# A change to a kernel

A Trainium2 kernel in raw Bass for eight cores. Each change is traced through the code before it is run; then its result is given, and at the end why.

## The inputs

The reference program's inputs, by name, type and shape, before any split over the cores:

~~~text
x: float32 [16, 256, 512]
ctx_2048: float32 [16, 256, 512]
mask_SxS2_bc0: bool [256, 256]
mask_BxS2_bk0: bool [16, 256]
L0_attn_Wqkv_w: float32 [576, 512]
L0_attn_Wqkv_b: float32 [576]
L0_attn_out_w: float32 [512, 512]
L0_attn_out_b: float32 [512]
L0_xattn_Wq: float32 [512, 512]
L0_xattn_bq: float32 [512]
L0_xattn_Wk: float32 [128, 512]
L0_xattn_bk: float32 [128]
L0_xattn_Wv: float32 [128, 512]
L0_xattn_bv: float32 [128]
L0_xattn_Wo: float32 [512, 512]
L0_xattn_bo: float32 [512]
L0_ffn_W0: float32 [2048, 512]
L0_ffn_bias0: float32 [2048]
L0_ffn_W1: float32 [512, 2048]
L0_ffn_bias1: float32 [512]
~~~

## The kernel

This version passes the check below. Parts that the changes do not touch are left out, as marked.

~~~python
from contextlib import ExitStack
import concourse.bass as bass
from concourse import mybir
ALU = mybir.AluOpType
ACT = mybir.ActivationFunctionType
AX = mybir.AxisListType
F32 = mybir.dt.float32
F32R = mybir.dt.float32r
BF16 = mybir.dt.bfloat16
F16 = mybir.dt.float16
U32 = mybir.dt.uint32
U8 = mybir.dt.uint8
I32 = mybir.dt.int32
CORES = 8
B = 16 // CORES
P = 128
D = 512
DC = D // P
S = 256
NT = S // P
# ... lines 21 to 23 left out
TT = TOK // P
BIG = 1e30
# ... lines 26 to 38 stand in the diff
        self.HD = head_dim
        self.NB = P // head_dim
        self.NH = self.NB * DC
# ... lines 42 to 47 stand in the diff
            width = P * (qt + 1) if causal else S
            n = 512 // width
# ... lines 50 to 52 left out
        for qt in range(NT):
            key_tiles = range(qt + 1) if causal else range(NT)
            for half in range(halves):
                blocks = [halves * j + half for j in range(4)]
                for kt in key_tiles:
                    first, last = (half, kt) == (0, 0), (half, kt) == (halves - 1, key_tiles[-1])
                    self.groups.append((qt, half, blocks, kt, first, last))
# ... lines 60 to 130 stand in the diff
shift_turn S0.0, max_unit S0.6-7, v_project S1, max_unit S0.8-9, q_project S1.0, max_unit S0.10, score_unit S0.0, max_unit S0.11,
score_unit S0.1-2, v_turn S1, shift_turn S0.1, score_unit S0.3, q_project S1.1, values_group S0.0, score_unit S0.4-7, max_unit S1.0,
# ... lines 133 to 158 left out
    for step in text.replace("\n", " ").split(","):
# ... lines 160 to 173 left out
def build(nc, a, out):
    SELF, CROSS = Attention("self", 32, True), Attention("cross", 16, False)
    with ExitStack() as es:
        def sb(stack, name, shape, dt):
            return stack.enter_context(nc.sbuf_tensor(name, shape, dt))
        def pb(stack, name, shape, dt=F32):
            return stack.enter_context(nc.psum_tensor(name, shape, dt))
        def sem(name):
            return es.enter_context(nc.semaphore(name))
        ident = sb(es, "ident", [P, P], F32)
# ... lines 184 to 194 stand in the diff
        with ExitStack() as early:
            probs = sb(early, "probs", [P, 2, 4, 512], F32)
# ... lines 197 to 200 left out
        recip = sb(es, "recip", [P, 512], F32)
        inverses = sb(es, "inverses", [P, 2, 16], F32)
        heads = sb(es, "heads", [P, 512], F32)
# ... lines 204 to 210 stand in the diff
        padc_words = sb(es, "padc_words", [P, B * NT // 4], U32)
        padc_f = sb(es, "padc_f", [P, B * NT], F32)
        bias0 = sb(es, "bias0", [P, FC], F32)
        for A in (SELF, CROSS):
# ... lines 215 to 226 left out
        CROSS.mask_q0 = sb(es, "cross_mask_q0", [P, NT, S], BF16)
        CROSS.mask_k0 = sb(es, "cross_mask_k0", [P, NT, S], BF16)
# ... lines 229 to 237 stand in the diff
            SELF.wkv = [sb(early, f"self_wkv{n}", [P, DC, P + SELF.VD], F32R) for n in range(2)]
            CROSS.wkv = [sb(early, f"cross_wkv{n}", [P, DC, P + CROSS.VD], F32R) for n in range(2)]
# ... lines 240 to 245 left out
        w1r = [[sb(es, f"w1r{slot}{n}", [P, 4, D], F32R) for n in range(2)] for slot in range(2)]
        operands = 8 * D + 8 * (P + SELF.VD) + 8 * (P + CROSS.VD) + 8 * DC * S + CROSS.NB * S
# ... lines 248 to 260 stand in the diff
            proj = [pb(early, f"proj{n}", [P, 512]) for n in range(2)]
# ... lines 262 to 264 left out
            sums_ps = pb(early, "sums_ps", [P, 512])
        even_ps, odd_ps = heads_ps, sums_ps
# ... lines 267 to 273 stand in the diff
            A.shift_rows = nc.dram_tensor(f"{A.name}_shift_rows", [B, NT, A.NH, P], F32, kind="Internal").ap()
            A.w = {k: a[f"{A.name}_{k}"] for k in ("wq", "wkv", "wo", "bq", "bk", "bv", "bo")}
        x_loaded = [[sem(f"x_loaded{m}{t}") for t in range(NT)] for m in range(B)]
        self_biases_in, cross_biases_in, masks_in, ffn_biases_in = (
            sem("self_biases_in"), sem("cross_biases_in"), sem("masks_in"), sem("ffn_biases_in"))
# ... lines 279 to 292 stand in the diff
            A.k_lo, A.kb_ready, A.v_ready, A.v_done, A.v_use_ready = (sem(f"{A.name}_{n}") for n in (
# ... lines 294 to 300 left out
            A.q_spilled, A.k_stacked = ([sem(f"{A.name}_{n}{m}") for m in range(B)] for n in ("q_spilled", "k_stacked"))
# ... lines 302 to 308 stand in the diff
        def score_bank(A, m, u):
# ... lines 310 to 324 left out
        SELF.wkv_chunk, SELF.wq_chunk, CROSS.wkv_chunk, SELF.wo_chunk, CROSS.wq_chunk, CROSS.wo_chunk = 0, 2, 3, 6, 9, 11
# ... lines 326 to 358 left out
        def _(sp):
# ... lines 360 to 387 left out
            def spill_q(A, m):
                sp.wait_ge(A.q_lo, DC * (m + 1))
                for part in range(2):
                    for t in range(NT):
                        sp.dma_start(A.q_rows[m, part, t], q_parts[m][part][:, :, t * P:(t + 1) * P].bitcast(F32)).then_inc(A.q_spilled[m], 16)
# ... lines 393 to 401 stand in the diff
            def spill_k(A, m):
                sp.wait_ge(A.k_lo, m + 1)
                for part in range(2):
                    sp.dma_start(A.k_rows[m, part], A.k_parts[part][:, :].bitcast(F32)).then_inc(k_spilled[m], 16)
# ... lines 406 to 412 stand in the diff
                    sp.dma_start(A.k_stack[m][row * A.HD:(row + 1) * A.HD, :, :].bitcast(F32), of).then_inc(A.k_stacked[m], 16)
# ... lines 414 to 448 stand in the diff
                sp.wait_ge(out_ready[t % 2], t // 2 + 1)
                sp.dma_start(out[t // NT, t % NT * P:(t % NT + 1) * P, :], x_keep[:, t // NT, t % NT, :]).then_inc(stored, 16)
            sp.wait_ge(stored, 16 * TT)
        @block.gpsimd
        def _(pool):
# ... lines 454 to 469 left out
            pool.affine_select(out=SELF.mask_q0[:, :, :], in_=SELF.mask_q0[:, :, :], compare_op=ALU.is_ge, fill=-BIG, base=0,
# ... lines 471 to 482 stand in the diff
                pool.tensor_tensor(low, staged(n), high.bitcast(F32), ALU.subtract).then_inc(split_lo_pool, 1)
            def bias_residual(A, m, t):
                if m == 0 and t == 0:
# ... lines 486 to 505 stand in the diff
                pool.wait_ge(padf_set, m + 1)
                pool.tensor_tensor(mask_q[m][:, :, :], CROSS.mask_q0[:, :, :], spread(pad_f[:, :], NT), ALU.add).then_inc(mask_q_ready, 1)
            def k_spread(A, m):
                pool.wait_ge(A.k_hi, m + 1)
                if m:
                    pool.wait_ge(A.max_ready, A.NU * m)
                else:
# ... lines 513 to 519 stand in the diff
                pool.wait_ge(e_ready, t + 1)
                pool.tensor_tensor(x_keep[:, t // NT, t % NT, :], x_keep[:, t // NT, t % NT, :], e16[:, t, :], ALU.add).then_inc(out_ready[0], 1)
        @block.scalar
        def _(act):
            probs_group = [0]
            probs_read = {}
            def split_high(n):
# ... lines 527 to 566 left out
            def shift_copy(A, m, t):
# ... lines 568 to 571 left out
            def exponential(A, m, u):
                place = probs_group[0] % 2
# ... lines 574 to 580 stand in the diff
                act.activation(probs[:, place, u % 4, :], score_bank(A, m, u)[1][:, :], ACT.Exp, bias=pad, scale=A.scale).then_inc(A.exp_done, 1)
# ... lines 582 to 606 stand in the diff
                    act.wait_ge(A.o_ready, NT * m + t)
# ... lines 608 to 610 left out
            def ffn_turned(t):
# ... lines 612 to 614 left out
            def gelu(n):
                f, t0, t1 = FFN_STEPS[n]
                cols = slice(t0 * P, t1 * P)
# ... lines 618 to 621 left out
                if n >= 2:
# ... lines 623 to 629 stand in the diff
        def _(dve):
            def split_low(n):
                high, low = chunks[n][1]
                dve.wait_ge(split_hi, n + 1)
                dve.tensor_tensor(low, staged(n), high.bitcast(F32), ALU.subtract).then_inc(split_lo_dve, 1)
# ... lines 635 to 691 stand in the diff
                                  xt[m][0][:, :, t * P:(t + 1) * P].bitcast(F32), ALU.subtract).then_inc(A.xt_lo, 1)
            def q_low(A, m, half):
# ... lines 694 to 736 left out
            def shifts(A, m, t):
                dve.wait_ge(A.max_done, A.NU * m + A.max_units_of_tile[t])
                if m:
# ... lines 740 to 774 stand in the diff
                                  ht[0][:, :, :].rearrange("p c q -> p (c q)").bitcast(F32), ALU.subtract).then_inc(A.ht_lo, 1)
            def add_residual(A, m, t):
# ... lines 777 to 779 left out
            def hidden(n):
                f, t0, t1 = FFN_STEPS[n]
                cols = slice(t0 * P, t1 * P)
                if n == 0:
                    dve.wait_ge(CROSS.pv_done, CROSS.NG * B)
                dve.wait_ge(gelu_done, n + 1)
# ... lines 786 to 794 stand in the diff
            dve.wait_ge(ffn_biases_in, 32)
# ... lines 796 to 802 left out
        def _(pe):
# ... lines 804 to 888 left out
            def score_unit(A, m, u):
                qt, half, blocks, kt, first, last = A.groups[u // 4]
# ... lines 891 to 901 stand in the diff
                    pe.wait_ge(A.shift_stacked[m][qt], 16)
# ... lines 903 to 909 stand in the diff
                mm.then_inc(A.score_ready, 1)
                freed[name] = (A.exp_done, A.NU * m + u + 1)
            groups = [0]
            def values_group(A, m, k):
                qt, half, blocks, kt, first, last = A.groups[k]
                pe.wait_ge(A.exp_done, A.NU * m + 4 * (k + 1))
                if k == 0:
                    pe.wait_ge(A.v_use_ready, (1 if A.causal else 2) * (m + 1))
# ... lines 918 to 924 stand in the diff
                    products = ((even_ps, odd_ps)[half], lambda g: A.v_use[m][:, kt, g, :]),
                    first, last = kt == 0, kt == NT - 1
                for out_ps, w_of in products:
                    for j, g in enumerate(blocks):
                        mm = pe.matmul(out_ps[32 * j:32 * j + 32, :], w_of(g), probs[:, groups[0] % 2, j, :],
# ... lines 930 to 1016 left out
        own = {n: v[B * c:B * (c + 1)] for n, v in split.items()}
# ... lines 1018 to 1025 left out
~~~

## The check

Each version is built for the chip and then run in the instruction-level simulator with its race detector on. The run must end, and the outputs must be finite and agree with the reference within bounds. A version can fail by a data race, a semaphore race, a deadlock, NaN or inf, wrong values, a read of memory that it has not written, or a refusal by the build. The simulator fills memory that was never written with NaN and refuses most reads of bytes that still belong to an earlier tile. The race detector takes semaphore waits and drains, with what follows from them, as order. Queue order serves between TensorE's matmuls and transposes, except in the row-tile case below; on another engine it does not order a compute instruction's write after an earlier compute instruction's read, whatever the distance. It also counts as data races, when nothing orders them, two engines on one PSUM bank and 32-partition quadrant, reads included; two matmuls from different row tiles of one tiling mode into one bank and quadrant; and two Pool instructions in which different Q7 cores both read or both write the same 16 partitions, the cores being counted from each operand's start partition. A wait on an engine's compute instruction covers its earlier compute instructions. Most reads of SBUF or PSUM bytes last written under another tensor's name are refused, padding included.

## Change 1, to the kernel above

~~~diff
--- before.py
+++ after.py
@@ -26,13 +26,12 @@
 SHIFT_MAX = 1e29
 FLOOR = 3e38
 EPS = 1e-5
-SHIFT_ROW = 96
-STACK = 97
 SPLIT_CHUNKS = FC // 4 * 3
 FFN_STEPS = [(f, NT * m, NT * (m + 1)) for m in range(B) for f in range(SPLIT_CHUNKS)] + [(f, 0, TT) for f in range(SPLIT_CHUNKS, FC)]
 NSTEPS = len(FFN_STEPS)
 WARM_UP = 28
 LAG = 2
+FFN_NORMS = [(0, 0, 1), (1, 0), (1, 1)]
 class Attention:
     def __init__(self, name, head_dim, causal):
         self.name = name
@@ -42,6 +41,7 @@
         self.causal = causal
         self.KB = 1 if causal else self.NB
         self.VD = head_dim * self.KB
+        self.shift_row, self.stack = 3 * head_dim, 3 * head_dim + 1
         self.scale = float(head_dim) ** -0.5
         self.max_units = []
         for qt in range(NT):
@@ -60,71 +60,52 @@
         self.NG = len(self.groups)
         self.NU = 4 * self.NG
         assert self.NU == len(self.max_units)
-        self.by_dma = lambda m, t: not causal and m == 0
-        self.copies = lambda m, t: sum(1 if self.by_dma(*divmod(k, NT)) else 2 for k in range(NT * m + t + 1))
         self.groups_of_tile = [sum(g[0] <= t for g in self.groups) for t in range(NT)]
         self.max_units_of_tile = [sum(u[0] <= t for u in self.max_units) for t in range(NT)]
 def spread(ap, times):
     return ap.unsqueeze(1).broadcast_to([ap.shape[0], times, ap.shape[1]])
-def inverse_root(dve, var, n, tiles, sem, base):
-    r, a, h = tiles
-    dve.tensor_scalar(h, var, EPS, None, ALU.add).then_inc(sem, 1)
-    dve.wait_ge(sem, base + 1)
-    dve.tensor_scalar(a.bitcast(I32), h.bitcast(I32), 1, None, ALU.arith_shift_right).then_inc(sem, 1)
-    dve.wait_ge(sem, base + 2)
-    dve.tensor_scalar(r.bitcast(I32), a.bitcast(I32), -1, 0x5F3759DF, ALU.mult, ALU.add)
-    dve.tensor_scalar(h, h, -0.5, None, ALU.mult).then_inc(sem, 1)
-    for k in range(3):
-        start = base + 3 + (n + 1) * k
-        dve.wait_ge(sem, start)
-        for t in range(n):
-            dve.scalar_tensor_tensor(out=a[:, t:t + 1], in0=r[:, t:t + 1], scalar=h[:, t:t + 1], in1=r[:, t:t + 1], op0=ALU.mult, op1=ALU.mult).then_inc(sem, 1)
-        dve.wait_ge(sem, start + n)
-        dve.scalar_tensor_tensor(out=r, in0=a, scalar=1.5, in1=r, op0=ALU.add, op1=ALU.mult).then_inc(sem, 1)
 SYNC_ORDER = """
 load_x 0, load_chunk 0-1, load_x 1, load_chunk 2-3, load_biases C, load_biases S, load_chunk 4, spill_q S0, load_chunk 5, stack_k S0,
 spill_shift S0.0, stack_q S0.0, stack_shift S0.0, load_chunk 6, stack_q S0.1, stack_k S1, load_chunk 7, spill_shift S0.1, stack_shift S0.1,
-load_chunk 8, load_pad 0, spill_q S1, load_chunk 9, load_pad 1, stack_q S1.0, spill_shift S1.0, spill_k C0, stack_shift S1.0, load_chunk 10,
-stack_q S1.1, stack_k C0, spill_shift S1.1, load_chunk 11, stack_shift S1.1, spill_q C0, spill_shift C0.0, stack_q C0.0, stack_shift C0.0,
-spill_shift C0.1, stack_q C0.1, gather_sums C0.0, stack_shift C0.1, spill_k C1, spill_inverses C0.0, stack_k C1, load_chunk 12,
-spread_inverses C0.0, load_ffn_biases, spill_q C1, load_chunk 13, spill_shift C1.0, stack_q C1.0, stack_shift C1.0, gather_sums C0.1,
-spill_inverses C0.1, stack_q C1.1, spread_inverses C0.1, spill_shift C1.1, stack_shift C1.1, load_chunk 14-27
+load_chunk 8, load_pad 0, spill_q S1, load_chunk 9, load_pad 1, stack_q S1.0, spill_shift S1.0, spill_k C0, stack_shift S1.0,
+load_chunk 10, stack_q S1.1, stack_k C0, spill_shift S1.1, load_chunk 11, stack_shift S1.1, spill_q C0, spill_shift C0.0, stack_q C0.0,
+stack_shift C0.0, spill_shift C0.1, stack_q C0.1, stack_shift C0.1, spill_k C1, stack_k C1, load_chunk 12, load_ffn_biases, spill_q C1,
+load_chunk 13, spill_shift C1.0, stack_q C1.0, stack_shift C1.0, stack_q C1.1, spill_shift C1.1, stack_shift C1.1, load_chunk 14-27
 """
 POOL_ORDER = """
-split_low 3, bias_residual S0.0, split_low 4-5, bias_residual S0.1, split_low 6-8, bias_residual S1.0, query_mask 0, split_low 9,
-k_spread C0, clear_stack 0, bias_residual S1.1, clear_stack 1, query_mask 1, k_spread C1, split_low 10, normalise C0.0, head_low C0.0,
-split_low 11, bias_residual C0.0, normalise C0.1, bias_residual C0.1, head_low C0.1, split_low 12-15, bias_residual C1.0, split_low 16,
-bias_residual C1.1, split_low 17-27
+root S0, set_ones 0-1, split_low 3, bias_residual S0.0, root S1, split_low 4-5, bias_residual S0.1, split_low 6-8, bias_residual S1.0,
+query_mask 0, split_low 9, root C0, k_spread C0, bias_residual S1.1, query_mask 1, root C1, k_spread C1, split_low 10, head_low C0.0,
+split_low 11, bias_residual C0.0, bias_residual C0.1, ffn_root 0.0.1, head_low C0.1, split_low 12-15, bias_residual C1.0, ffn_root 1.0,
+split_low 16, bias_residual C1.1, ffn_root 1.1, split_low 17-27
 """
 SCALAR_ORDER = """
 split_high 0-1, turned_high S0.0-1, split_high 2, k_high S0, v_bias S0, q_high S0.0-1, split_high 3-4, turned_high S1.0-1, shift_copy S0.0,
-k_high S1, split_high 5, v_bias S1, q_high S1.0, exponential S0.0-2, shift_copy S0.1, exponential S0.3, split_high 6-7, exponential S0.4-10,
-head_high S0.0, exponential S0.11, q_high S1.1, split_high 8, head_high S0.1, k_high C0, split_high 9, shift_copy S1.0, v_bias C0,
-exponential S1.0-2, turned_high C0.0, exponential S1.3, turned_high C0.1, shift_copy S1.1, q_high C0.0, exponential S1.4-7, q_high C0.1,
-exponential S1.8, head_high S1.0, exponential S1.9-11, shift_copy C0.0, head_high S1.1, exponential C0.0-1, k_high C1, exponential C0.2-9,
-v_bias C1, exponential C0.10-15, turned_high C1.0-1, split_high 10, shift_copy C0.1, split_high 11, take_heads C0.0, q_high C1.0-1,
-exponential C0.16-23, head_high C0.0, exponential C0.24-30, shift_copy C1.0, exponential C0.31, take_heads C0.1, exponential C1.0-9,
-head_high C0.1, exponential C1.10-11, shift_copy C1.1, split_high 12, exponential C1.12-13, split_high 13, exponential C1.14-19,
-split_high 14, odd_lanes C1.0, exponential C1.20-23, split_high 15, exponential C1.24-28, split_high 16, exponential C1.29-31,
-ffn_turned 0-1, head_high C1.0, split_high 17, odd_lanes C1.1, gelu 0, split_high 18, gelu 1-3, split_high 19, gelu 4, head_high C1.1,
-split_high 20, gelu 5, split_high 21, gelu 6-7, split_high 22, gelu 8-9, ffn_turned 2-3, gelu 10-11, split_high 23, gelu 12-14,
-split_high 24, gelu 15-17, split_high 25, gelu 18, split_high 26, gelu 19-25, split_high 27, gelu 26-27
+k_high S1, split_high 5, v_bias S1, q_high S1.0, exponential S0.0-2, shift_copy S0.1, exponential S0.3, split_high 6-7,
+exponential S0.4-10, head_high S0.0, exponential S0.11, q_high S1.1, split_high 8, head_high S0.1, k_high C0, split_high 9,
+shift_copy S1.0, v_bias C0, exponential S1.0-2, turned_high C0.0, exponential S1.3, turned_high C0.1, shift_copy S1.1, q_high C0.0,
+exponential S1.4-7, q_high C0.1, exponential S1.8, head_high S1.0, exponential S1.9-11, shift_copy C0.0, head_high S1.1,
+exponential C0.0-1, k_high C1, exponential C0.2-9, v_bias C1, exponential C0.10-15, turned_high C1.0-1, split_high 10, shift_copy C0.1,
+split_high 11, q_high C1.0-1, exponential C0.16-23, head_high C0.0, exponential C0.24-30, shift_copy C1.0, exponential C0.31,
+exponential C1.0-9, head_high C0.1, exponential C1.10-11, shift_copy C1.1, split_high 12, exponential C1.12-13, split_high 13,
+exponential C1.14-19, split_high 14, exponential C1.20-23, split_high 15, exponential C1.24-28, split_high 16, exponential C1.29-31,
+ffn_turned 0-1, head_high C1.0, split_high 17, gelu 0, split_high 18, gelu 1-3, split_high 19, gelu 4, head_high C1.1, split_high 20,
+gelu 5, split_high 21, gelu 6-7, split_high 22, gelu 8-9, ffn_turned 2-3, gelu 10-11, split_high 23, gelu 12-14, split_high 24, gelu 15-17,
+split_high 25, gelu 18, split_high 26, gelu 19-25, split_high 27, gelu 26-27
 """
 VECTOR_ORDER = """
 norm_stats S0, set_idents, norm_apply S0, split_low 0-1, turned_low S0.0-1, set_masks, split_low 2, k_low S0, k_spread S0, v_for_use S0,
 norm_stats S1, q_low S0.0, max_scan S0.0, q_low S0.1, max_scan S0.1, norm_apply S1, max_scan S0.2-3, turned_low S1.0-1, max_scan S0.4,
-shifts S0.0, max_scan S0.5-7, k_low S1, max_scan S0.8-9, k_spread S1, max_scan S0.10-11, shifts S0.1, v_for_use S1, invert S0.0.0-1,
-normalise S0.0, max_scan S1.0-1, q_low S1.0-1, max_scan S1.2, head_low S0.0, invert S0.1.0-1, add_residual S0.0, normalise S0.1,
-max_scan S1.3, head_low S0.1, max_scan S1.4-5, shifts S1.0, k_low C0, add_residual S0.1, norm_stats C0, max_scan S1.6-9, norm_apply C0,
-max_scan S1.10, v_for_use C0, turned_low C0.0, max_scan S1.11, turned_low C0.1, shifts S1.1, invert S1.0.0-1, normalise S1.0, q_low C0.0,
-max_scan C0.0-11, q_low C0.1, max_scan C0.12-13, head_low S1.0, max_scan C0.14-15, shifts C0.0, invert S1.1.0, max_scan C0.16, invert S1.1.1,
-max_scan C0.17, normalise S1.1, max_scan C0.18-19, add_residual S1.0, head_low S1.1, max_scan C0.20, k_low C1, max_scan C0.21,
-add_residual S1.1, max_scan C0.22-26, norm_stats C1, max_scan C0.27-29, norm_apply C1, v_for_use C1, max_scan C0.30-31, shifts C0.1,
-turned_low C1.0-1, even_lanes C0.0, q_low C1.0, invert_rows C0.0, max_scan C1.0-9, q_low C1.1, max_scan C1.10-16, shifts C1.0,
-max_scan C1.17-19, even_lanes C0.1, max_scan C1.20, add_residual C0.0, invert_rows C0.1, max_scan C1.21-31, shifts C1.1, add_residual C0.1,
-ffn_norm 0.0.1, even_lanes C1.0, invert C1.0.0-1, normalise C1.0, head_low C1.0, even_lanes C1.1, hidden 0, invert C1.1.0, hidden 1,
-invert C1.1.1, hidden 2-3, normalise C1.1, add_residual C1.0, hidden 4, head_low C1.1, ffn_norm 1.0, add_residual C1.1, hidden 5-7,
-ffn_norm 1.1, hidden 8-27
+shifts S0.0, max_scan S0.5-7, k_low S1, max_scan S0.8-9, k_spread S1, max_scan S0.10-11, shifts S0.1, v_for_use S1, invert S0.0,
+normalise S0.0, max_scan S1.0-1, q_low S1.0-1, max_scan S1.2, head_low S0.0, invert S0.1, add_residual S0.0, normalise S0.1, max_scan S1.3,
+head_low S0.1, max_scan S1.4-5, shifts S1.0, k_low C0, add_residual S0.1, norm_stats C0, max_scan S1.6-9, norm_apply C0, max_scan S1.10,
+v_for_use C0, turned_low C0.0, max_scan S1.11, turned_low C0.1, shifts S1.1, invert S1.0, normalise S1.0, q_low C0.0, max_scan C0.0-11,
+q_low C0.1, max_scan C0.12-13, head_low S1.0, max_scan C0.14-15, shifts C0.0, invert S1.1, max_scan C0.16, max_scan C0.17, normalise S1.1,
+max_scan C0.18-19, add_residual S1.0, head_low S1.1, max_scan C0.20, k_low C1, max_scan C0.21, add_residual S1.1, max_scan C0.22-26,
+norm_stats C1, max_scan C0.27-29, norm_apply C1, v_for_use C1, max_scan C0.30-31, shifts C0.1, turned_low C1.0-1, invert C0.0,
+normalise C0.0, q_low C1.0, max_scan C1.0-9, q_low C1.1, max_scan C1.10-16, shifts C1.0, max_scan C1.17-19, invert C0.1, normalise C0.1,
+max_scan C1.20, add_residual C0.0, max_scan C1.21-31, shifts C1.1, add_residual C0.1, ffn_stats 0.0.1, ffn_norm 0.0.1, invert C1.0,
+normalise C1.0, head_low C1.0, invert C1.1, normalise C1.1, hidden 0, hidden 1, hidden 2-3, add_residual C1.0, hidden 4, head_low C1.1,
+ffn_stats 1.0, ffn_norm 1.0, add_residual C1.1, hidden 5-7, ffn_stats 1.1, ffn_norm 1.1, hidden 8-27
 """
 TENSOR_ORDER = """
 turn S0.0-1, k_project S0, v_project S0, v_turn S0, q_project S0.0-1, max_unit S0.0-3, turn S1.0-1, max_unit S0.4-5, k_project S1,
@@ -184,11 +165,11 @@
         ident16 = sb(es, "ident16", [P, P], BF16)
         ident_h = sb(es, "ident_h", [P, P], F16)
         x_keep = sb(es, "x_keep", [P, B, NT, D], F32)
-        stats = sb(es, "stats", [P, NT, 6], F32)
-        mv = sb(es, "mv", [P, NT, 2], F32)
-        square = sb(es, "square", [P, NT], F32)
-        half_var = sb(es, "half_var", [P, NT], F32)
-        rstd = sb(es, "rstd", [P, NT], F32)
+        stats = sb(es, "stats", [P, B, NT, 6], F32)
+        mv = sb(es, "mv", [P, B, NT, 2], F32)
+        var_eps = sb(es, "var_eps", [P, B, NT], F32)
+        rstd = sb(es, "rstd", [P, B, NT], F32)
+        minus_half = sb(es, "minus_half", [P, NT], F32)
         gate = sb(es, "gate", [P, 6], F32)
         stage = sb(es, "stage", [P, 2, 1024], F32)
         RING = 4
@@ -204,7 +185,6 @@
         ht = [sb(es, f"ht{n}", [P, DC, P], F32R) for n in range(2)]
         wo = [sb(es, f"wo{n}", [P, DC, D], F32R) for n in range(2)]
         ones_v = sb(es, "ones_v", [P, 2, 32], F32)
-        lane_half = sb(es, "lane_half", [P, 2], F32)
         mask_words = sb(es, "mask_words", [P, 2, NT, S // 4], U32)
         pad_words = sb(es, "pad_words", [P, S // 4], U32)
         pad_f = sb(es, "pad_f", [P, S], F32)
@@ -229,9 +209,9 @@
         with ExitStack() as early:
             SELF.mask_q0 = sb(early, "self_mask_q0", [P, NT, S], BF16)
             SELF.mask_k0 = sb(early, "self_mask_k0", [P, NT, S], BF16)
-            SELF.k_stack = [sb(early, f"self_k_stack{m}", [STACK, SELF.KB, S], F32R) for m in range(B)]
-        sums = sb(es, "sums", [P, 2, 512], F32)
-        k_stack1 = sb(es, "cross_k_stack1", [STACK, CROSS.KB, S], F32R)
+            SELF.k_stack = [sb(early, f"self_k_stack{m}", [SELF.stack, SELF.KB, S], F32R) for m in range(B)]
+        turned = sb(es, "turned", [P, 2 * 512 + 16], F32)
+        k_stack1 = sb(es, "cross_k_stack1", [P // 2, CROSS.KB, S], F32R)
         bias1 = SELF.bo
         with ExitStack() as early:
             wq = [sb(early, f"wq{n}", [P, DC, D], F32R) for n in range(2)]
@@ -248,13 +228,13 @@
         sb(es, "rest_of_operands", [P, operands - 4 * 4096], F32)
         with ExitStack() as early:
             x_norm = sb(early, "x_norm", [P, NT, D], F32)
-            CROSS.k_stack = [sb(early, "cross_k_stack0", [STACK, CROSS.KB, S], F32R), k_stack1]
+            CROSS.k_stack = [sb(early, "cross_k_stack0", [P // 2, CROSS.KB, S], F32R), k_stack1]
         xn16 = sb(es, "xn16", [P, TT, D], F16)
         xf = sb(es, "xf", [P, DC, TOK], F32R)
         with ExitStack() as early:
-            SELF.q_stack = [sb(early, f"self_q_stack{m}", [STACK, NT, SELF.NH, P], F32R) for m in range(B)]
+            SELF.q_stack = [sb(early, f"self_q_stack{m}", [SELF.stack, NT, SELF.NH, P], F32R) for m in range(B)]
         with ExitStack() as early:
-            CROSS.q_stack = [sb(early, "cross_q_stack", [STACK, NT, CROSS.NH, P], F32R)] * B
+            CROSS.q_stack = [sb(early, "cross_q_stack", [CROSS.stack, NT, CROSS.NH, P], F32R)] * B
         w0r.append([sb(es, f"w0r2{n}", [P, DC, 512], F32R) for n in range(2)])
         w1r.append([sb(es, f"w1r2{n}", [P, 4, D], F32R) for n in range(2)])
         with ExitStack() as early:
@@ -267,7 +247,6 @@
         turn_ps = [pb(es, f"ffn_turn{n}", [P, 2 * D], F16) for n in range(2)]
         up_ps = [pb(es, f"up{n}", [P, TOK]) for n in range(2)]
         down_ps = [pb(es, f"down{n}", [P, D]) for n in range(TT)]
-        inverse_rows = nc.dram_tensor("inverse_rows", [B, NT, 4, 2, 512], F32, kind="Internal").ap()
         for A in (SELF, CROSS):
             A.q_rows = nc.dram_tensor(f"{A.name}_q_rows", [B, 2, NT, P, DC, P], F32, kind="Internal").ap()
             A.k_rows = nc.dram_tensor(f"{A.name}_k_rows", [B, 2, P, S], F32, kind="Internal").ap()
@@ -279,14 +258,14 @@
         first_in, chunk_in = [sem(f"first_in{n}") for n in range(3)], [sem(f"chunk_in{n}") for n in range(2)]
         split_hi, split_lo_dve, split_lo_pool = sem("split_hi"), sem("split_lo_dve"), sem("split_lo_pool")
         ident_set, masks_set, consts_set, stacks_set = sem("ident_set"), sem("masks_set"), sem("consts_set"), sem("stacks_set")
-        ones_set = sem("ones_set")
+        halves_set = sem("halves_set")
         pad_loaded, padf_set, mask_q_ready = [sem(f"pad_loaded{m}") for m in range(B)], sem("padf_set"), sem("mask_q_ready")
-        odd_copied, mixed, swapped = sem("odd_copied"), sem("mixed"), sem("swapped")
-        sums_copied, inverted = sem("sums_copied"), sem("inverted")
-        sums_in, inverses_out, inverses_in = ([sem(f"{n}{k}") for k in range(NT)] for n in ("sums_in", "inverses_out", "inverses_in"))
+        divided = sem("divided")
         for A in (SELF, CROSS):
             A.ln_step, A.xn_ready, A.t_ready, A.xt_hi, A.xt_lo = (sem(f"{A.name}_{n}") for n in (
                 "ln_step", "xn_ready", "t_ready", "xt_hi", "xt_lo"))
+            A.eps_added, A.rooted = sem(f"{A.name}_eps_added"), sem(f"{A.name}_rooted")
+            A.turned_back, A.sums_turned = sem(f"{A.name}_turned_back"), sem(f"{A.name}_sums_turned")
             A.q_ready, A.q_hi, A.q_lo, A.k_ready, A.k_hi = (sem(f"{A.name}_{n}") for n in (
                 "q_ready", "q_hi", "q_lo", "k_ready", "k_hi"))
             A.v_turned = sem(f"{A.name}_v_turned")
@@ -302,7 +281,7 @@
             A.q_stacked, A.shift_spilled, A.shift_stacked = (
                 [[sem(f"{A.name}_{n}{m}{t}") for t in range(NT)] for m in range(B)] for n in ("q_stacked", "shift_spilled", "shift_stacked"))
         k_spilled = [sem(f"k_spilled{m}") for m in range(B)]
-        ffn_ln, ffn_xn_ready, ffn_t_ready, ffn_xt_ready = sem("ffn_ln"), sem("ffn_xn_ready"), sem("ffn_t_ready"), sem("ffn_xt_ready")
+        ffn_ln, ffn_eps_added, ffn_rooted, ffn_xn_ready, ffn_t_ready, ffn_xt_ready = sem("ffn_ln"), sem("ffn_eps_added"), sem("ffn_rooted"), sem("ffn_xn_ready"), sem("ffn_t_ready"), sem("ffn_xt_ready")
         up_ready, gelu_done, hid_ready, used = sem("up_ready"), sem("gelu_done"), sem("hid_ready"), sem("used")
         e_ready, out_ready, stored = sem("e_ready"), [sem("out_ready0"), sem("out_ready1")], sem("stored")
         block = es.enter_context(nc.Block())
@@ -393,9 +372,10 @@
             def stack_q(A, m, t):
                 sp.wait_ge(A.q_spilled[m], 16 * 2 * NT)
                 if not A.causal:
-                    sp.wait_ge(stacks_set, 3 + t)
                     if m:
                         sp.wait_ge(A.score_ready, A.NU * (m - 1) + 4 * A.groups_of_tile[t])
+                    else:
+                        sp.wait_ge(SELF.score_ready, SELF.NU * (t + 1))
                 for part, row in ((0, 0), (1, 1), (0, 2)):
                     sp.dma_start(A.q_stack[m][row * A.HD:(row + 1) * A.HD, t, :, :].rearrange("d (g c) q -> d g (c q)", c=DC).bitcast(F32),
                                  A.q_rows[m, part, t].rearrange("(g d) c q -> d g (c q)", d=A.HD)).then_inc(A.q_stacked[m][t], 16)
@@ -406,7 +386,7 @@
             def stack_k(A, m):
                 sp.wait_ge(A.k_lo, m + 1)
                 if not A.causal:
-                    sp.wait_ge(stacks_set, 2)
+                    sp.wait_ge(stacks_set, m + 1)
                     sp.wait_ge(k_spilled[m], 16 * 2)
                 for part, row in ((0, 0), (0, 1), (1, 2)):
                     of = A.k_parts[part][0:A.HD, :].unsqueeze(1).bitcast(F32) if A.causal else A.k_rows[m, part].rearrange("(g d) s -> d g s", d=A.HD)
@@ -414,35 +394,15 @@
             def spill_shift(A, m, t):
                 sp.wait_ge(A.shift_t_done, NT * m + t + 1)
                 sp.dma_start(A.shift_rows[m, t], A.shift_t[:, t, :].bitcast(F32)).then_inc(A.shift_spilled[m][t], 16)
-            def gather_sums(A, m, t):
-                k = NT * m + t
-                sp.wait_ge(sums_copied, 2 * (k + 1))
-                if k:
-                    sp.wait_ge(inverses_out[k - 1], 32)
-                for h in range(2):
-                    sp.dma_start(inverses[:, h, :], sums[A.HD * (1 - h):P:32, h, :]).then_inc(sums_in[k], 16)
-            def spill_inverses(A, m, t):
-                k = NT * m + t
-                sp.wait_ge(inverted, k + 1)
-                for h in range(2):
-                    sp.dma_start(inverse_rows[m, t, :, h].rearrange("j (p n) -> j p n", n=16), inverses[:, h, :]).then_inc(inverses_out[k], 16)
-            def spread_inverses(A, m, t):
-                k = NT * m + t
-                sp.wait_ge(inverses_out[k], 32)
-                if k:
-                    sp.wait_ge(A.heads_ready, k)
-                else:
-                    sp.wait_ge(SELF.heads_ready, NT * B)
-                sp.dma_start(recip[:, :], inverse_rows[m, t].rearrange("j h n -> (j h) n").unsqueeze(1).broadcast_to([A.NB, A.HD, 512])).then_inc(inverses_in[k], 16)
             def stack_shift(A, m, t):
                 sp.wait_ge(A.shift_spilled[m][t], 16)
                 if not A.causal:
-                    sp.wait_ge(stacks_set, 3 + t)
                     if m:
                         sp.wait_ge(A.score_ready, A.NU * (m - 1) + 4 * A.groups_of_tile[t])
-                sp.dma_start(A.q_stack[m][SHIFT_ROW:STACK, t, :, :].bitcast(F32), A.shift_rows[m, t:t + 1]).then_inc(A.shift_stacked[m][t], 16)
-            do = dict(load_x=load_x, load_chunk=load_chunk, load_biases=load_biases, load_ffn_biases=load_ffn_biases, load_pad=load_pad, spill_q=spill_q, stack_q=stack_q, spill_k=spill_k, stack_k=stack_k, spill_shift=spill_shift, stack_shift=stack_shift,
-                      gather_sums=gather_sums, spill_inverses=spill_inverses, spread_inverses=spread_inverses)
+                    else:
+                        sp.wait_ge(SELF.score_ready, SELF.NU * (t + 1))
+                sp.dma_start(A.q_stack[m][A.shift_row:A.stack, t, :, :].bitcast(F32), A.shift_rows[m, t:t + 1]).then_inc(A.shift_stacked[m][t], 16)
+            do = dict(load_x=load_x, load_chunk=load_chunk, load_biases=load_biases, load_ffn_biases=load_ffn_biases, load_pad=load_pad, spill_q=spill_q, stack_q=stack_q, spill_k=spill_k, stack_k=stack_k, spill_shift=spill_shift, stack_shift=stack_shift)
             for step, args in steps(SYNC_ORDER, SELF, CROSS):
                 do[step](*args)
             for t in range(TT):
@@ -471,12 +431,22 @@
                                pattern=[[P, NT], [-1, S]], channel_multiplier=1).then_inc(masks_set, 1)
             pool.affine_select(out=SELF.mask_k0[:, :, :], in_=SELF.mask_k0[:, :, :], compare_op=ALU.is_ge, fill=-BIG, base=0,
                                pattern=[[-P, NT], [1, S]], channel_multiplier=-1).then_inc(masks_set, 1)
-            for m in range(B):
-                pool.memset(CROSS.k_stack[m][0:SHIFT_ROW, :, :].bitcast(F32), 0.0).then_inc(stacks_set, 1)
-            pool.wait_ge(stacks_set, 2)
-            for m in range(B):
-                pool.memset(CROSS.k_stack[m][SHIFT_ROW:STACK, :, :].bitcast(F32), 1.0).then_inc(ones_set, 1)
-            pool.wait_ge(ones_set, B)
+            pool.memset(minus_half[:, :], -0.5).then_inc(halves_set, 1)
+            def set_ones(m):
+                pool.memset(CROSS.k_stack[m][:, :, :].bitcast(F32), 1.0).then_inc(stacks_set, 1)
+            def root(A, m):
+                pool.wait_ge(halves_set, 1)
+                pool.wait_ge(A.ln_step, 2 * NT * (m + 1))
+                roots(m, range(NT), A.eps_added, A.rooted, m + 1)
+            def ffn_root(m, *tiles):
+                k = FFN_NORMS.index((m, *tiles))
+                pool.wait_ge(ffn_ln, 2 * sum(len(n) - 1 for n in FFN_NORMS[:k + 1]))
+                roots(m, tiles, ffn_eps_added, ffn_rooted, k + 1)
+            def roots(m, tiles, eps_added, rooted, count):
+                cols = slice(tiles[0], tiles[-1] + 1)
+                pool.tensor_scalar(var_eps[:, m, cols], mv[:, m, cols, 1], EPS, None, ALU.add).then_inc(eps_added, 1)
+                pool.wait_ge(eps_added, count)
+                pool.tensor_tensor(rstd[:, m, cols], var_eps[:, m, cols], minus_half[:, cols], ALU.pow).then_inc(rooted, 1)
             def split_low(n):
                 high, low = chunks[n][1]
                 pool.wait_ge(split_hi, n + 1)
@@ -486,20 +456,13 @@
                     pool.wait_ge(self_biases_in if A.causal else cross_biases_in, 64)
                 pool.wait_ge(A.xn_ready, NT * m + t + 1)
                 pool.tensor_tensor(x_keep[:, m, t, :], x_keep[:, m, t, :], A.bo[:, :], ALU.add).then_inc(A.res_biased, 1)
-            def normalise(A, m, t):
-                pool.wait_ge(inverses_in[NT * m + t], 16)
-                pool.wait_ge(mixed, NT * m + t + 1)
-                pool.tensor_tensor(heads[:, :], heads[:, :], recip[:, :], ALU.mult).then_inc(A.heads_ready, 1)
             def head_low(A, m, t):
                 pool.wait_ge(A.ht_hi, NT * m + t + 1)
                 pool.tensor_tensor(ht[1][:, :, :].rearrange("p c q -> p (c q)"), heads[:, :],
                                    ht[0][:, :, :].rearrange("p c q -> p (c q)").bitcast(F32), ALU.subtract).then_inc(A.ht_lo, 1)
-            def clear_stack(t):
-                pool.wait_ge(SELF.score_ready, SELF.NU * (t + 1))
-                pool.memset(CROSS.q_stack[0][:, t, :, :].bitcast(F32), 0.0).then_inc(stacks_set, 1)
             def query_mask(m):
                 pool.wait_ge(pad_loaded[m], 16)
-                pool.wait_ge(consts_set, 13)
+                pool.wait_ge(consts_set, 12)
                 if m:
                     pool.wait_ge(mask_q_ready, m)
                 pool.tensor_scalar(pad_f[:, :], pad_words[:, :].bitcast(U8), -BIG, None, ALU.mult).then_inc(padf_set, 1)
@@ -513,7 +476,7 @@
                     pool.wait_ge(SELF.max_ready, SELF.NU * B)
                 for g in range(A.NB):
                     pool.tensor_scalar(A.k_blocks[m][:, g, :], A.k_parts[0][:, :].bitcast(F32), A.block_mask[:, g:g + 1], None, ALU.mult).then_inc(A.kb_ready, 1)
-            do = dict(split_low=split_low, query_mask=query_mask, k_spread=k_spread, bias_residual=bias_residual, clear_stack=clear_stack, normalise=normalise, head_low=head_low)
+            do = dict(split_low=split_low, set_ones=set_ones, root=root, ffn_root=ffn_root, query_mask=query_mask, k_spread=k_spread, bias_residual=bias_residual, head_low=head_low)
             for step, args in steps(POOL_ORDER, SELF, CROSS):
                 do[step](*args)
             for t in range(0, TT, 2):
@@ -574,7 +537,7 @@
                 if u % 4 == 0 and place in probs_read:
                     act.wait_ge(*probs_read[place])
                 if u == 0 and not A.causal and m == 0:
-                    act.wait_ge(consts_set, 13)
+                    act.wait_ge(consts_set, 12)
                 act.wait_ge(A.score_ready, A.NU * m + u + 1)
                 kt = A.groups[u // 4][3]
                 pad = 0.0 if A.causal else padc_f[:, m * NT + kt:m * NT + kt + 1]
@@ -582,25 +545,6 @@
                 if u % 4 == 3:
                     probs_read[place] = (A.pv_done, A.NG * m + u // 4 + 1)
                     probs_group[0] += 1
-            def take_heads(A, m, t):
-                k = NT * m + t
-                act.wait_ge(A.pv_done, A.NG * m + A.groups_of_tile[t])
-                if k:
-                    act.wait_ge(sums_in[k - 1], 32)
-                    act.wait_ge(A.ht_lo, k)
-                else:
-                    act.wait_ge(SELF.ht_lo, NT * B)
-                act.activation(sums[:, 0, :], even_ps[:, :], ACT.Copy).then_inc(sums_copied, 1)
-                act.activation(sums[:, 1, :], odd_ps[:, :], ACT.Copy).then_inc(sums_copied, 1)
-                act.activation(heads[:, :], odd_ps[:, :], ACT.Copy, scale=lane_half[:, 1:2]).then_inc(odd_copied, 1)
-            def odd_lanes(A, m, t):
-                act.wait_ge(A.pv_done, A.NG * m + A.groups_of_tile[t])
-                if NT * m + t:
-                    act.wait_ge(A.ht_lo, NT * m + t)
-                else:
-                    act.wait_ge(SELF.ht_lo, NT * B)
-                for h, to in ((1, heads[:, :]), (0, recip[:, :])):
-                    act.activation(to, odd_ps[:, :], ACT.Copy, scale=lane_half[:, h:h + 1]).then_inc(odd_copied, 1)
             def head_high(A, m, t):
                 act.wait_ge(A.heads_ready, NT * m + t + 1)
                 if NT * m + t:
@@ -623,7 +567,7 @@
                     act.wait_ge(hid_ready, n - 1)
                 act.activation(h16[:, n % 2, cols], up_ps[n % 2][:, cols], ACT.Gelu, bias=bias0[:, f:f + 1]).then_inc(gelu_done, 1)
             do = dict(split_high=split_high, turned_high=turned_high, q_high=q_high, k_high=k_high, v_bias=v_bias, shift_copy=shift_copy, exponential=exponential,
-                      take_heads=take_heads, odd_lanes=odd_lanes, head_high=head_high, ffn_turned=ffn_turned, gelu=gelu)
+                      head_high=head_high, ffn_turned=ffn_turned, gelu=gelu)
             for step, args in steps(SCALAR_ORDER, SELF, CROSS):
                 do[step](*args)
         @block.vector
@@ -635,57 +579,49 @@
             for m in range(B):
                 dve.memset(SELF.v_use[m][:, :, :, :], 0.0).then_inc(consts_set, 1)
                 dve.memset(CROSS.v_use[m][:, :, :, :], 1.0).then_inc(consts_set, 1)
-                dve.memset(SELF.k_stack[m][SHIFT_ROW:STACK, :, :].bitcast(F32), 1.0).then_inc(consts_set, 1)
+                dve.memset(SELF.k_stack[m][SELF.shift_row:SELF.stack, :, :].bitcast(F32), 1.0).then_inc(consts_set, 1)
             dve.memset(ones_v[:, :, :], 1.0).then_inc(consts_set, 1)
             def set_idents():
                 dve.wait_ge(ident_set, 8)
                 dve.tensor_copy(ident16[:, :], ident[:, :]).then_inc(consts_set, 1)
                 dve.tensor_copy(ident_h[:, :], ident[:, :]).then_inc(consts_set, 1)
             def set_masks():
-                dve.wait_ge(ident_set, 8)
-                dve.tensor_reduce(lane_half[:, :], CROSS.block_mask[:, :].rearrange("p (j h) -> p h j", h=2), AX.X, ALU.add).then_inc(consts_set, 1)
                 dve.wait_ge(masks_in, 48)
                 dve.tensor_scalar(CROSS.mask_q0[:, :, :], mask_words[:, 0].bitcast(U8), -BIG, None, ALU.mult).then_inc(consts_set, 1)
                 dve.tensor_scalar(CROSS.mask_k0[:, :, :], mask_words[:, 1].bitcast(U8), -BIG, None, ALU.mult).then_inc(consts_set, 1)
                 dve.tensor_scalar(padc_f[:, :], padc_words[:, :].bitcast(U8), -BIG, None, ALU.mult).then_inc(consts_set, 1)
-                dve.wait_ge(consts_set, 13)
-            statistics_read = [None]
-            def statistics(rows, tiles, arrived, step, base):
+                dve.wait_ge(consts_set, 12)
+            def statistics(m, tiles, arrived, step, base):
                 for t, rows_in in zip(tiles, arrived):
                     dve.wait_ge(*rows_in)
-                    dve.bn_stats(stats[:, t, :], rows[:, t, :]).then_inc(step, 1)
-                n, cols = len(tiles), slice(tiles[0], tiles[-1] + 1)
-                dve.wait_ge(step, base + n)
-                if statistics_read[0]:
-                    dve.wait_ge(*statistics_read[0])
+                    dve.bn_stats(stats[:, m, t, :], x_keep[:, m, t, :]).then_inc(step, 1)
+                dve.wait_ge(step, base + len(tiles))
                 dve.memset(gate[:, 4:5], 0.0)
                 for t in tiles:
-                    dve.bn_aggr(mv[:, t, :], stats[:, t, :]).then_inc(step, 1)
-                dve.wait_ge(step, base + 2 * n)
-                inverse_root(dve, mv[:, cols, 1], n, (rstd[:, cols], square[:, cols], half_var[:, cols]), step, base + 2 * n)
+                    dve.bn_aggr(mv[:, m, t, :], stats[:, m, t, :]).then_inc(step, 1)
             def norm_stats(A, m):
+                if not A.causal:
+                    dve.wait_ge(SELF.xn_ready, NT * (m + 1))
                 arrived = [(x_loaded[m][t], 16) if A.causal else (SELF.o_done, NT * m + t + 1) for t in range(NT)]
-                statistics(x_keep[:, m], range(NT), arrived, A.ln_step, (5 * NT + 6) * m)
+                statistics(m, range(NT), arrived, A.ln_step, 2 * NT * m)
             def norm_apply(A, m):
-                dve.wait_ge(A.ln_step, (5 * NT + 6) * (m + 1))
+                dve.wait_ge(A.rooted, m + 1)
                 if m:
                     dve.wait_ge(A.t_ready, NT * m)
                 elif not A.causal:
                     dve.wait_ge(SELF.t_ready, NT * B)
                 for t in range(NT):
-                    dve.tensor_scalar(x_norm[:, t, :], x_keep[:, m, t, :], mv[:, t, 0:1], rstd[:, t:t + 1], ALU.subtract, ALU.mult).then_inc(A.xn_ready, 1)
-                statistics_read[0] = (A.xn_ready, NT * (m + 1))
-            ffn_signals = [0]
+                    dve.tensor_scalar(x_norm[:, t, :], x_keep[:, m, t, :], mv[:, m, t, 0:1], rstd[:, m, t:t + 1], ALU.subtract, ALU.mult).then_inc(A.xn_ready, 1)
+            def ffn_stats(m, *tiles):
+                k = FFN_NORMS.index((m, *tiles))
+                dve.wait_ge(CROSS.xn_ready, NT * (m + 1))
+                arrived = [(CROSS.o_done, NT * m + t + 1) for t in tiles]
+                statistics(m, tiles, arrived, ffn_ln, 2 * sum(len(n) - 1 for n in FFN_NORMS[:k]))
             def ffn_norm(m, *tiles):
-                last = NT * m + tiles[-1] + 1
-                arrived = [(CROSS.o_done, NT * m + t + 1) for t in tiles]
-                statistics(x_keep[:, m], tiles, arrived, ffn_ln, ffn_signals[0])
-                ffn_signals[0] += 5 * len(tiles) + 6
-                dve.wait_ge(ffn_ln, ffn_signals[0])
+                dve.wait_ge(ffn_rooted, FFN_NORMS.index((m, *tiles)) + 1)
                 dve.wait_ge(CROSS.t_ready, NT * B)
                 for t in tiles:
-                    dve.tensor_scalar(xn16[:, NT * m + t, :], x_keep[:, m, t, :], mv[:, t, 0:1], rstd[:, t:t + 1], ALU.subtract, ALU.mult).then_inc(ffn_xn_ready, 1)
-                statistics_read[0] = (ffn_xn_ready, last)
+                    dve.tensor_scalar(xn16[:, NT * m + t, :], x_keep[:, m, t, :], mv[:, m, t, 0:1], rstd[:, m, t:t + 1], ALU.subtract, ALU.mult).then_inc(ffn_xn_ready, 1)
             def turned_low(A, m, t):
                 dve.wait_ge(A.xt_hi, NT * m + t + 1)
                 dve.tensor_tensor(xt[m][1][:, :, t * P:(t + 1) * P], proj[t][:, :].rearrange("p (c q) -> p c q", c=DC),
@@ -740,35 +676,46 @@
                     dve.wait_ge(A.shift_t_ready, NT * (m - 1) + t + 1)
                 dve.tensor_scalar(A.shift[:, t, :].rearrange("p (g c) -> p g c", c=DC), A.row_max[:, t, :, :], -1.0, SHIFT_MAX,
                                   ALU.mult, ALU.min).then_inc(A.shift_ready, 1)
-            def even_lanes(A, m, t):
-                wanted = ((0, heads[:, :]),) if A.by_dma(m, t) else ((0, heads[:, :]), (1, recip[:, :]))
-                dve.wait_ge(odd_copied, A.copies(m, t))
-                for h, to in wanted:
-                    dve.scalar_tensor_tensor(out=to, in0=even_ps[:, :], scalar=lane_half[:, h:h + 1], in1=to, op0=ALU.mult, op1=ALU.add).then_inc(mixed, 1)
-            def invert_rows(A, m, t):
-                dve.wait_ge(sums_in[NT * m + t], 32)
-                dve.reciprocal(inverses[:, :, :], inverses[:, :, :]).then_inc(inverted, 1)
-            def invert(A, m, t, part):
+            def invert(A, m, t):
+                k = NT * m + t
+                dve.wait_ge(A.pv_done, A.NG * m + A.groups_of_tile[t])
                 if A.causal:
-                    dve.wait_ge(A.pv_done, A.NG * m + A.groups_of_tile[t])
-                    if NT * m + t:
-                        dve.wait_ge(A.heads_ready, NT * m + t)
+                    if k:
+                        dve.wait_ge(A.heads_ready, k)
+                    dve.transpose(recip[:, :], sums_ps[:, :]).then_inc(A.sums_turned, 1)
+                    dve.wait_ge(A.sums_turned, k + 1)
+                    dve.reciprocal(inverses[:, 0, :], recip[:, :].rearrange("p (n b) -> p n b", b=32)[:, :, 0]).then_inc(A.recip_done, 1)
+                    dve.wait_ge(A.recip_done, k + 1)
+                    dve.transpose(recip[:, :].rearrange("p (n b) -> p n b", b=32), inverses[:, 0, :].unsqueeze(2).broadcast_to([P, 16, 32])).then_inc(A.turned_back, 1)
                 else:
-                    dve.wait_ge(mixed, A.copies(m, t))
-                of = sums_ps if A.causal else recip
-                cols = slice(part * 256, (part + 1) * 256)
-                dve.reciprocal(recip[:, cols], of[:, cols]).then_inc(A.recip_done, 1)
+                    if k:
+                        dve.wait_ge(divided, 2 * k)
+                    else:
+                        dve.wait_ge(SELF.ht_lo, NT * B)
+                    dve.transpose(turned[:, 0:512], even_ps[:, :]).then_inc(A.sums_turned, 1)
+                    dve.transpose(turned[:, 528:1040], odd_ps[:, :]).then_inc(A.sums_turned, 1)
+                    dve.wait_ge(A.sums_turned, 2 * (k + 1))
+                    dve.reciprocal(inverses[:, :, :], turned[:, 16:1040].rearrange("p (h n b) -> p h n b", h=2, b=32)[:, :, :, 0]).then_inc(A.recip_done, 1)
             def normalise(A, m, t):
-                dve.wait_ge(A.recip_done, 2 * (NT * m + t + 1) if A.causal else 2 * (t + 1))
+                k = NT * m + t
                 if A.causal:
-                    if NT * m + t:
-                        dve.wait_ge(A.ht_lo, NT * m + t)
+                    dve.wait_ge(A.turned_back, k + 1)
+                    if k:
+                        dve.wait_ge(A.ht_lo, k)
                     dve.tensor_tensor(heads[:, :], heads_ps[:, :], recip[:, :], ALU.mult).then_inc(A.heads_ready, 1)
                 else:
-                    dve.memset(gate[:, 5:6], 0.0)
-                    dve.stream_shuffle(recip[:, :], recip[:, :], [(lane + A.HD) % 32 for lane in range(32)]).then_inc(swapped, 1)
-                    dve.wait_ge(swapped, t + 1)
-                    dve.tensor_tensor(heads[:, :], heads[:, :], recip[:, :], ALU.mult).then_inc(A.heads_ready, 1)
+                    dve.wait_ge(A.recip_done, k + 1)
+                    if k:
+                        dve.wait_ge(A.heads_ready, k)
+                    lanes = recip[:, :].rearrange("p (n b) -> p n b", b=32)
+                    for h, first in ((0, 0), (1, 528)):
+                        values = turned[:, first:first + 512].rearrange("p (n b) -> p n b", b=32)
+                        own = slice(A.HD * h, A.HD * (h + 1))
+                        dve.tensor_tensor(lanes[:, :, own], values[:, :, own], inverses[:, h, :].unsqueeze(2).broadcast_to([P, 16, A.HD]), ALU.mult).then_inc(divided, 1)
+                    dve.wait_ge(divided, 2 * (k + 1))
+                    if k:
+                        dve.wait_ge(A.ht_lo, k)
+                    dve.transpose(heads[:, :], recip[:, :]).then_inc(A.heads_ready, 1)
             def head_low(A, m, t):
                 dve.wait_ge(A.ht_hi, NT * m + t + 1)
                 dve.tensor_tensor(ht[1][:, :, :].rearrange("p c q -> p (c q)"), heads[:, :],
@@ -786,9 +733,9 @@
                 if n >= RING:
                     dve.wait_ge(used, n - RING + 1)
                 dve.tensor_copy(hid[:, n % RING, cols], h16[:, n % 2, cols]).then_inc(hid_ready, 1)
-            do = dict(split_low=split_low, set_idents=set_idents, set_masks=set_masks, norm_stats=norm_stats, norm_apply=norm_apply, ffn_norm=ffn_norm, turned_low=turned_low,
+            do = dict(split_low=split_low, set_idents=set_idents, set_masks=set_masks, norm_stats=norm_stats, norm_apply=norm_apply, ffn_stats=ffn_stats, ffn_norm=ffn_norm, turned_low=turned_low,
                       q_low=q_low, k_low=k_low, k_spread=k_spread, v_for_use=v_for_use, max_scan=max_scan,
-                      shifts=shifts, even_lanes=even_lanes, invert_rows=invert_rows, invert=invert, normalise=normalise, head_low=head_low,
+                      shifts=shifts, invert=invert, normalise=normalise, head_low=head_low,
                       add_residual=add_residual, hidden=hidden)
             for step, args in steps(VECTOR_ORDER, SELF, CROSS):
                 do[step](*args)
@@ -891,11 +838,8 @@
                 g = blocks[u % 4]
                 masked = not A.causal or kt == qt
                 if u == 0:
-                    if A.causal and m == 0:
-                        pe.wait_ge(stacks_set, 2)
-                    elif m == 0:
-                        pe.wait_ge(consts_set, 13)
-                        pe.wait_ge(ones_set, B)
+                    if m == 0 and not A.causal:
+                        pe.wait_ge(consts_set, 12)
                     pe.wait_ge(A.k_stacked[m], 16 * 3)
                 if u == (4 * A.groups_of_tile[qt - 1] if qt else 0):
                     pe.wait_ge(A.q_stacked[m][qt], 16 * 3)
@@ -903,7 +847,7 @@
                 name, score = score_bank(A, m, u)
                 wait_free(name)
                 out = score[:, :]
-                mm = pe.matmul(out, A.k_stack[m][:, 0 if A.causal else g, kt * P:(kt + 1) * P],
+                mm = pe.matmul(out, A.k_stack[m][0:A.stack, 0 if A.causal else g, kt * P:(kt + 1) * P],
                                A.q_stack[m][:, qt, g * DC:(g + 1) * DC, :], start=True, stop=not masked)
                 if masked:
                     mm = pe.matmul(out, ident16[:, :], spread(A.mask_k0[:, kt, qt * P:(qt + 1) * P], DC), start=False, stop=True)
@@ -918,7 +862,7 @@
                 if first:
                     wait_free("heads")
                 if last:
-                    freed["heads"] = (A.heads_ready, NT * m + qt + 1) if A.causal else (mixed, A.copies(m, qt))
+                    freed["heads"] = (A.heads_ready, NT * m + qt + 1) if A.causal else (A.sums_turned, 2 * (NT * m + qt + 1))
                 if A.causal:
                     products = (heads_ps, lambda g: A.v_use[m][:, kt, 0, :]), (sums_ps, lambda g: ones_v[:, half, :])
                 else:
~~~

### Trace

1. The hunks, in order.
 - Constants: `SHIFT_ROW`/`STACK` become `A.shift_row`/`A.stack` (SELF 96/97, CROSS 48/49). `FFN_NORMS` is new.
 - `by_dma`, `copies` and `inverse_root` go.
 - Order texts: Sync loses the gather/spill/spread steps. Pool gains `set_ones`, `root` and `ffn_root` and loses `clear_stack` and `normalise`. Scalar loses `take_heads` and `odd_lanes`. Vector gets one `invert` per tile, and `ffn_stats` beside `ffn_norm`.
 - SBUF: `stats`, `mv` and `rstd` gain a B axis; `var_eps`, `minus_half` and `turned` are new; `lane_half` and `sums` go; the CROSS stacks have fewer partitions.
 - Semaphores: `halves_set`, `divided`, `eps_added`, `rooted`, `turned_back`, `sums_turned`, `ffn_eps_added` and `ffn_rooted` are new.
 - Sync: `stack_q` and `stack_shift` wait on `SELF.score_ready`; `stack_k` waits for `m + 1` stacks.
 - Pool: ones in the K stacks, and the power -0.5.
 - Vector: statistics rewritten; inversion and the CROSS normalisation rewritten by transposes.
 - PE: the `0:A.stack` slice, the count 12, and a new `freed["heads"]`.

2. Consts count. Each m gives three increments (6), `ones_v` one (7), `set_idents` two (9), `set_masks` three (12). The waits on 12 agree with that.

3. CROSS stacks. `set_ones` fills 64 partitions of `k_stack[m]` with 1.0. After `stacks_set >= m + 1`, DMA writes rows 0–47, so row 48 stays 1. PE reads 0:49. `q_stack` rows 0–47 come from `stack_q` and row 48 from `stack_shift`, so every row read is written under its own name. CROSS tile t occupies 16384 bytes over `SELF.q_stack[t]`. Its first write waits for `SELF.NU * (t + 1)` scores, after the last SELF read of that tile. No stale row is read.

4. Does `turned` (4160 bytes) collide? The closed stack beneath it held two 1024-byte masks and two 1024-byte K stacks, 4096 bytes. It exceeds them by 64 bytes, and `k_stack1` starts after it. Its first write, `invert C0.0`, waits for CROSS `pv_done`, which covers the earlier SELF products on PE. The growth is small.

5. Indices of the cross inversion. Even goes to columns 0–511, odd to 528–1039. The view from 16 takes 16+32n for h=0 (even lane 16, a sum) and 528+32n for h=1 (odd lane 0, a sum). Its last even index is 496, so 512–527 is never read. `own` is lanes 0–15 of the even block and 16–31 of the odd block. Transposing `recip` returns lanes to partitions in 32×32 blocks, as the Trainium skill's VectorE page describes. The layout holds.

6. Reuse of those tiles. For k=1, `turned` and `inverses` wait for `divided >= 2`. `recip` waits for `heads_ready >= 1` and `heads` for `ht_lo >= 1`. For k=0, `SELF.ht_lo >= 4` covers the last SELF use. The PE bank is freed at `sums_turned` 2, 4, 6, 8, after both PSUM reads. In SELF, `recip_done` stands between the read of `recip` and the transpose back into it. These accesses are ordered.

7. Statistics reuse. CROSS statistics of m wait for `SELF.xn_ready >= 2(m+1)`, and `norm_apply` had waited for `rooted`, so Pool's reads of `mv` and `var_eps` are past. `ffn_stats` waits likewise on `CROSS.xn_ready`. `ln_step` reaches 4 then 8, equal to `2 * NT * (m + 1)`. Within `roots`, `eps_added` separates the add from the power. The values are ordered; whether the queues can progress is a separate question.

8. Early roots in Pool's queue. `root S0` needs `x` and `norm_stats S0`, first in the Vector order. `root C0` needs SELF residuals of m=0; `bias_residual S0.0` and `S0.1` precede it on Pool, and SELF `head_low` is on Vector. `root C1` needs SELF o_done 4; `bias_residual S1.1` and `k_spread C0` both precede it. None of them waits on a later Pool step.

9. The FFN roots. Pool reads: `bias_residual C0.0, bias_residual C0.1, ffn_root 0.0.1, head_low C0.1`. With k=0, `ffn_root` executes `pool.wait_ge(ffn_ln, 2 * sum(...))`, that is `ffn_ln >= 4`. Can four increments come without the next Pool step?
 - They come only from `ffn_stats 0.0.1`: two `bn_stats` and two `bn_aggr`.
 - Its second `bn_stats` sits behind `(CROSS.o_done, NT * m + t + 1)` = `CROSS.o_done >= 2`, the residual of cross tile 0.1.
 - That is `add_residual C0.1` on Vector, which adds the output projection of tile 0.1.
 - The projection takes both `ht[0]` and `ht[1]`. `ht[1]` for tile 0.1 is written by `head_low C0.1`, the second increment of `CROSS.ht_lo`.
 - Vector's order has `head_low` only for C1.0 and C1.1 in CROSS; C0.0 and C0.1 are Pool's. So the only writer follows `ffn_root 0.0.1` in Pool's queue.

10. Could an earlier count release it? `CROSS.ht_lo` is 1 after `head_low C0.0`. The bodies of the PE projection and of `add_residual` are left out. The projection must have the low part of its own tile, and the surrounding protocol counts each tile once (`ht_hi >= NT * m + t + 1`, `ht_lo`). `head_low C1.0` cannot supply the count: on Vector it comes after `ffn_stats 0.0.1`. The cycle is: Pool at `ffn_ln >= 4`; Vector at `add_residual C0.1`, or at `o_done` behind it; PE at the projection for `ht_lo` 2; Pool again. Prior `ffn_norm 0.0.1` computed its root on Vector, so Pool had no such wait before `head_low C0.1`.

11. The later roots. `ffn_root 1.0` and `1.1` follow `bias_residual C1.0` and `C1.1`, and those tiles' `head_low` runs on Vector before the matching `ffn_stats`. The cycle is confined to 0.0.1.

12. Weighing. The stack rows, transposes, reuse waits and counts close in steps 2–7. The queue cycle of steps 9–10 exists on every schedule, because both Pool steps are on one in-order queue. The forecast is that the run stops with Pool waiting in `ffn_root 0.0.1`; it relies on unprinted lines for two things: that the projection waits for its low part, and that `add_residual` waits for the projection and raises `o_done`.

Verdict before the run: it deadlocks (chance of passing: 4 in 100).

### Result

The version deadlocked.

~~~text
DeadlockException: Deadlock detected!
simulate(): machine quiescent with 54 timeline(s) still parked — deadlock:
  core 0 I-1489: parked on SemWait { wait: SyncWait { sync_type: semaphore, id: 210, ant_name: Some("cross_o_ready"), wait_mode: sem_ge_imm, wait_value: Some(2), wait_reg: None }, receive_overhead_ns: 11 }
  core 0 I-215: parked on SemWait { wait: SyncWait { sync_type: semaphore, id: 115, ant_name: Some("split_lo_pool"), wait_mode: sem_ge_imm, wait_value: Some(10), wait_reg: None }, receive_overhead_ns: 0 }
  core 0 I-2754: parked on SemWait { wait: SyncWait { sync_type: semaphore, id: 208, ant_name: Some("cross_ht_lo"), wait_mode: sem_ge_imm, wait_value: Some(2), wait_reg: None }, receive_overhead_ns: 29 }
~~~

## Trying a fix

Steps 9 and 10 found it: `cross_ht_lo` 2 is the projection's wait, `cross_o_ready` 2 likely `add_residual C0.1`; `split_lo_pool` 10 is chunk 12, behind Pool's root. The same slip: `ffn_root 1.0` and `1.1` precede splits that free `stage` before `gelu` 4 and 7. Root later.

~~~diff
--- before.py
+++ after.py
@@ -76,6 +76,6 @@
 root S0, set_ones 0-1, split_low 3, bias_residual S0.0, root S1, split_low 4-5, bias_residual S0.1, split_low 6-8, bias_residual S1.0,
 query_mask 0, split_low 9, root C0, k_spread C0, bias_residual S1.1, query_mask 1, root C1, k_spread C1, split_low 10, head_low C0.0,
-split_low 11, bias_residual C0.0, bias_residual C0.1, ffn_root 0.0.1, head_low C0.1, split_low 12-15, bias_residual C1.0, ffn_root 1.0,
-split_low 16, bias_residual C1.1, ffn_root 1.1, split_low 17-27
+split_low 11, bias_residual C0.0, bias_residual C0.1, head_low C0.1, ffn_root 0.0.1, split_low 12-15, bias_residual C1.0,
+split_low 16, bias_residual C1.1, split_low 17-19, ffn_root 1.0, split_low 20-21, ffn_root 1.1, split_low 22-27
 """
 SCALAR_ORDER = """
~~~

`head_low C0.1` now precedes the wait on `ffn_ln` 4. Splits through 19 depend only on Scalar steps before `gelu 4`, and splits 20 and 21 on steps before `gelu 6`, so neither needs the root behind it. No count changes. The left-out Tensor order and chunk layout could still close another cycle, and the first deadlock may have hidden a race in the new transposes; both seem less likely than a pass. Chance of passing: 85 in 100.

The patched version passed the check.

The patched version passed, so the order of `head_low C0.1` before `ffn_root 0.0.1` cures the reported cycle; it was not run on a chip. The moves of `ffn_root 1.0` and `ffn_root 1.1` were not run alone. That their old places deadlock rests on the left-out `load_chunk`, a guess that the try states as fact. `ffn_root 1.0` now follows splits 16 to 19 and `ffn_root 1.1` follows splits 17 to 21, and no part of the change is lost. `ffn_root 0.0.1` still precedes `split_low 12-15`.

## Why change 1 failed

`ffn_root 0.0.1` waits for `ffn_ln` 4, and the last of those increments needs the residual of cross tile 0.1, whose projection needs `head_low C0.1`, the next step of Pool's queue. A queue in program order cannot pass a wait whose increments depend on a later step of that queue. The projection's wait is left out of the code, but the parked wait for `cross_ht_lo` 2 shows it; no printed message shows Pool's own wait. Before the change Pool had no such wait, since the FFN root was computed by Vector inside `ffn_norm`.

If `load_chunk` waits for the split that frees a place of `stage`, the same rule forbids the old places of `ffn_root 1.0` and `ffn_root 1.1`.

A chip would hang too: the Trainium skill's debugging page lists an unsatisfiable set of semaphore waits as a cause of hangs.

The trace in hindsight. The forecast of a deadlock was right. Steps 9 and 10 decided it: recounted, k=0 gives 2 × 2 = 4 increments of `ffn_ln`, and the parked waits agree with step 10's assumption about the left-out bodies of the projection and `add_residual`.

Step 11, "The cycle is confined to 0.0.1", is unsupported: it checks `bias_residual` and `head_low` only and skips `hidden 4` and `hidden 5-7`, which precede `ffn_stats 1.0` and `ffn_stats 1.1`. In Scalar's queue `gelu 4` follows `split_high 19` and `gelu 7` follows `split_high 21`, and the loads of those chunks may wait for low splits that Pool had queued after the roots. The left-out waits of `load_chunk` would decide it; the patched version no longer has those placements.

To carry over. When work moves to another in-order queue with a wait, follow that wait back through every engine, and check that no increment it needs, weight splits included, comes from a later step of the same queue.
